# A change to a kernel

A Trainium2 kernel in raw Bass. Each change is traced through the code before it is run; then its result is given, and at the end why.

## The inputs

From the reference program:

~~~python
kernel_name = 'mk_vit_tower_d1_tok_img1024_r4_f1b3a9'
~~~

The reference program's inputs, by name, type and shape:

~~~text
x: float32 [32, 3, 96, 96]
L0_tok_W: float32 [256, 768]
L0_tok_b: float32 [256]
L0_tok_class_token: float32 [1, 1, 256]
L0_tok_pos_embedding: float32 [1, 37, 256]
L0_attn_ln1_w: float32 [256]
L0_attn_ln1_b: float32 [256]
L0_attn_q_w: float32 [256, 256]
L0_attn_q_b: float32 [256]
L0_attn_k_w: float32 [256, 256]
L0_attn_k_b: float32 [256]
L0_attn_v_w: float32 [256, 256]
L0_attn_v_b: float32 [256]
L0_attn_o_w: float32 [256, 256]
L0_attn_o_b: float32 [256]
L0_attn_ln2_w: float32 [256]
L0_attn_ln2_b: float32 [256]
L0_attn_fc_w: float32 [1024, 256]
L0_attn_fc_b: float32 [1024]
L0_attn_proj_w: float32 [256, 1024]
L0_attn_proj_b: float32 [256]
L0_ffn_gate_w: float32 [16, 256]
L0_ffn_Wg: float32 [16, 1024, 256]
L0_ffn_Wu: float32 [16, 1024, 256]
L0_ffn_Wd: float32 [16, 256, 1024]
L0_ffn_Sg: float32 [512, 256]
L0_ffn_Su: float32 [512, 256]
L0_ffn_Sd: float32 [256, 512]
~~~

## The kernel

This version passes the check below. Parts that the changes do not touch are left out, as marked.

~~~python
from contextlib import ExitStack
import numpy as np
import concourse.bass as bass
from concourse import mybir
P = 128
IMAGES, GRID, PATCH_K = 32, 36, 768
SEQ = GRID + 1
T = IMAGES * SEQ
TILES = -(-T // P)
TP = TILES * P
D = 256
KC = D // P
TKC = PATCH_K // P
H, HD = 16, 16
HH = H // 2
MLP = 1024
MC = MLP // P
E = 16
C = int(T * 2.0 / E)
HC = C // 2
HR = -(-HC // 16) * 16
SH = 512
SC = SH // P
ROW = D + E
# ... lines 25 to 27 left out
RBITS = 3
ROUNDS = BITS // RBITS
NOWHERE = 4096.0
# ... lines 31 to 37 stand in the diff
SPLIT = 256.0
XSPLIT = 64.0
# ... lines 40 to 45 stand in the diff
PARTS = (0, 32, 64)
BP = PARTS[-1] + 1
K_ID, K_TRI = 0, P
# ... lines 49 to 52 left out
K_SAME = K_IOTA + HC
# ... lines 54 to 57 left out
F16 = mybir.dt.float16
I32 = mybir.dt.int32
U32 = mybir.dt.uint32
# ... lines 61 to 63 left out
class Step:
    def __init__(self, i, c):
        self.i, self.c, self.par = i, c, c % 2
    @property
    def n(self):
        return self.i * 2 + self.c
    @property
    def half(self):
        return self.i + self.c // 2
    def off(self, k):
        return Step(self.i, self.c + k)
    def times(self, per, plus):
        return self.i * (2 * per) + (self.c * per + plus)
def vit_tower(nc, patches, sel, wtok, base, wqkv, bias, wo, wfc, wproj, cols, gate,
              wsh, wsd, wex, consts, out):
    with ExitStack() as ctx:
        def sb(name, shape, dt=F32):
            return ctx.enter_context(nc.sbuf_tensor(name, shape, dt))
        def sem(name):
            return ctx.enter_context(nc.semaphore(name))
        bank = [ctx.enter_context(nc.psum_tensor(f"bank{n}", [P, 512], F32)) for n in range(8)]
# ... lines 85 to 95 left out
        ps_gate, ps_up, ps_down = (bank[2], bank[5]), (bank[3], bank[6]), (bank[4], bank[7])
        ps_xt, ps_ot = bank[0], bank[1]
        rows = nc.dram_tensor("token_rows", (TP, ROW), F32).ap()
        parts = nc.dram_tensor("bias_parts", (len(PARTS), BIASES), BF16).ap()
        kst = sb("kst", [P, KCOLS])
        ident = kst[:, K_ID:K_ID + P]
# ... lines 102 to 117 left out
        wex_s = [sb(f"wex_s{b}", [P, WEX]) for b in range(2)]
        patch_s = [sb(f"patch_s{b}", [P, TKC, P]) for b in range(2)]
        h_all = sb("h_all", [P, TILES, D])
        x_all = sb("x_all", [P, TILES, D])
# ... lines 122 to 171 left out
        slot = sb("slot", [HC, E, 2], U32)
        gel_sh, up_sh = sb("gel_sh", [P, 512]), sb("up_sh", [P, 512])
        flat3 = lambda t: t[:].rearrange("p k n -> p (k n)")
        hshT = [flat3(wtok_s)[:, 0:TP], flat3(wqkv_s)[:, 0:TP], wex_s[1][:, WGU:WGU + TP], hsh_s[:]]
        as16 = lambda t: flat3(t).bitcast(F16)
        n16 = WGU // HALVES
# ... lines 178 to 193 left out
        for i, t in enumerate(SPLIT_TILES):
            lo = nfc + (len(SPLIT_TILES) + i) * npatch
            patch16[t] = [wex_s[0][:, lo + b * npatch // 2:lo + (b + 1) * npatch // 2].bitcast(F16)
# ... lines 197 to 201 left out
        wfc_raw = wex_s[0][:, 0:nfc]
        wfc16 = [as16(wfc_s)[:, b * nfc:(b + 1) * nfc] for b in range(2)]
        def w16(par, part, piece):
            if par == 0:
                return as16((wfc_s, wproj_s)[part])[:, piece * n16:(piece + 1) * n16]
            if part == 0:
                return as16(wsh_s)[:, piece * n16:(piece + 1) * n16]
# ... lines 209 to 229 stand in the diff
        w_in = {n: sem(f"in_{n}") for n in ("bias", "consts", "tok", "qkv", "o", "proj", "moe")}
        fc_in = [sem(f"fc_in{b}") for b in range(KC)]
        patch_in = [sem(f"patch_in{b}") for b in range(2)]
        first_in = [sem(f"first_in{c}") for c in range(4)]
        late_in = [sem(f"late_in{b}") for b in range(2)]
        raw_in = {t: sem(f"raw_in{t}") for t in SPLIT_TILES}
# ... lines 236 to 242 stand in the diff
        init_out = sem("init_out")
        spare_made, eo_cleared = sem("spare_made"), sem("eo_cleared")
# ... lines 245 to 261 left out
        v_passed, a_passed, p_passed = sem("v_passed"), sem("a_passed"), sem("p_passed")
# ... lines 263 to 275 left out
        slot_copied = sem("slot_copied")
        row_in = [sem(f"row_in{b}") for b in range(2)]
        whi_made, wlo_made = sem("whi_made"), sem("wlo_made")
        xhi_made, xlo_made = sem("xhi_made"), sem("xlo_made")
# ... lines 280 to 288 stand in the diff
        rows_of = lambda t: min(P, T - t * P)
        SHARED = [(lo, m) for lo in range(0, TP, SPAN) for m in range(SC)]
# ... lines 291 to 297 left out
        def _(sp):
# ... lines 299 to 301 left out
            half = TKC // 2
            marks = sel.bitcast(BF16)
            sp.dma_start(base_s[:], base).then_inc(w_in["tok"], 16)
# ... lines 305 to 313 left out
            sp.dma_start(patch_s[1][:, 0:half, :], patches[1, :, 0:half, :]).then_inc(patch_in[1], 16)
# ... lines 315 to 317 left out
            for n, q in enumerate(PARTS):
                sp.dma_start(bias_s[q:q + 1, :], parts[n:n + 1, :]).then_inc(bias_in, 16)
            for k in range(KC):
# ... lines 321 to 327 stand in the diff
                sp.wait_ge(y_made, s.times(1, 1))
                sp.dma_start(rows[bass.ds(s.n * P, P), 0:D], y_s[s.par][:]).then_inc(y_out[s.par], 16)
# ... lines 330 to 343 left out
            load_gu(Step(0, 0), 0)
# ... lines 345 to 350 left out
            load_gu(Step(0, 1), 1)
            sp.wait_ge(scores_made, 1)
            sp.dma_start(rows[:, D:ROW].rearrange("(t p) e -> p t e", p=P), score[:]).then_inc(score_out, 16)
            sp.wait_ge(sd_done, TILES)
            load_dn(Step(0, 1), 1)
            for t in range(0, TILES, 2):
# ... lines 357 to 364 stand in the diff
            next_gu(Step(0, 2))
            with sp.Fori(0, E // 2 - 2) as i:
# ... lines 367 to 373 left out
        def _(gp):
            gp.memset(warm[:], 0.0)
            gp.memset(ones_b[:], 1.0).then_inc(ones_made, 1)
# ... lines 377 to 384 stand in the diff
                gp.wait_ge(p_chain, base_count(1))
                return gp.tensor_tensor(rstd[:, k:k + 1], tmp[:, k:k + 1], nhalf[:], ALU.pow)
            def shift_of(k, t, at):
                gp.wait_ge(p_chain, at(2))
                return gp.tensor_tensor(shift[:, k:k + 1], rstd[:, k:k + 1], less[:, k, t:t + 1], ALU.mult)
# ... lines 390 to 394 left out
            def norm_a(s, at):
# ... lines 396 to 399 left out
                gp.tensor_tensor(tmp[:, 4:5], rstd[:, 0:1], rstd[:, 0:1], ALU.mult).then_inc(p_chain, 1)
                gp.wait_ge(p_chain, at(3))
                gp.tensor_tensor(tmp[:, 5:6], tmp[:, 4:5], spread[:, 0, s.n:s.n + 1], ALU.mult).then_inc(p_chain, 1)
# ... lines 403 to 409 left out
            def rest_of_x2(s):
                gp.wait_ge(x2hi_made, s.times(1, 1))
                gp.tensor_tensor(x2_16[1][:], x2T[:], x2_16[0][:], ALU.subtract).then_inc(x2lo_made, 1)
            def sum_hx(s):
                gp.wait_ge(x1_made, s.times(1, 1))
                gp.wait_ge(h2_made, s.times(1, 0))
                gp.tensor_tensor(hx[:], h_all[:, s.n, :], x_all[:, s.n, :], ALU.add).then_inc(hx_made, 1)
            count = 0
            def after(n):
                nonlocal count
                count += n
                base = count - n
# ... lines 422 to 438 left out
            rest_of_x2(Step(0, TILES - 1))
            sum_hx(Step(0, TILES - 1))
# ... lines 441 to 462 stand in the diff
                    gather(s.off(2), False)
                for k in range(2):
# ... lines 465 to 467 left out
            for j in range(EARLY, len(SHARED)):
                lo, m = SHARED[j]
                n = width(lo)
                gp.wait_ge(sup_made, j - EARLY + 1)
                gp.tensor_tensor(hshT[m][:, lo:lo + n], up_sh[:, (j % 2) * SPAN:(j % 2) * SPAN + n],
                                 gel_sh[:, (j % 2) * SPAN:(j % 2) * SPAN + n], ALU.mult).then_inc(phid_made, 1)
# ... lines 474 to 486 left out
            gp.wait_ge(scattered, 32 * E)
        @block.scalar
        def _(act):
# ... lines 490 to 498 left out
            act.dma_start(ident, consts[:, K_ID:K_TRI]).then_inc(w_in["consts"], 16)
# ... lines 500 to 507 left out
            def squares(k, t, src, done):
                nonlocal means
                means += 1
                act.sem_inc(a_passed, 1)
                act.activation(less[:, k, t:t + 1], total[:, k, t:t + 1], ACT.Copy, scale=-1 / D).then_inc(mean_made, 1)
                act.wait_ge(mean_made, means)
                act.sem_inc(a_passed, 1)
                act.activation(beside[:], src, ACT.Square, bias=less[:, k, t:t + 1],
                               accum_out=spread[:, k, t:t + 1]).then_inc(done, 1)
            def copy_h(s):
                act.wait_ge(tok_done, s.times(1, 1))
                act.activation(h_all[:, s.n, :], ps_tok(s.n)[:, 0:D], ACT.Copy,
                               scale=1 / (SPLIT * PSPLIT) if s.n in SPLIT_TILES else 1.0,
# ... lines 521 to 551 left out
            def affine(dst, src, col, w, b):
                for k in range(KC):
                    last = act.activation(dst[:, k, :], src[:, k * P:(k + 1) * P], ACT.Identity,
                                          scale=col[:, w + k:w + k + 1], bias=col[:, b + k:b + k + 1])
# ... lines 556 to 559 left out
            def negate_qk(s):
                act.wait_ge(qk_done, s.times(1, 1))
                act.wait_ge(qk_made, s.times(1, 0))
                act.activation(neg[:], ps_qk[:], ACT.Relu, scale=-1.0).then_inc(neg_made, 1)
            def exp_qk(s):
                act.wait_ge(neg_made, s.times(1, 1))
                act.activation(expo[:], neg[:], ACT.Exp, scale=-1.0).then_inc(exp_made, 1)
            def copy_v(s):
                act.wait_ge(v_done, s.times(1, 1))
                act.activation(vx[s.par][:].rearrange("p j e -> p (j e)"), ps_v[:, 0:D], ACT.Copy).then_inc(v_made, 1)
            def turn_attn(s):
                act.wait_ge(num_done, s.times(2, 2))
                act.activation(attnT[:].rearrange("p k t -> p (k t)"), ps_at, ACT.Copy).then_inc(attnT_made, 1)
            def turn_x2(s):
# ... lines 574 to 576 left out
                act.activation(x2_16[0][:], x2T[:], ACT.Copy).then_inc(x2hi_made, 1)
# ... lines 578 to 585 left out
            def turn_y(s):
                act.wait_ge(y_turned, s.times(1, 1))
                act.activation(yT[:, :, bass.ds(s.n * P, P)], ps_y.rearrange("p (k t) -> p k t", k=KC),
                               ACT.Copy).then_inc(yT_made, 1)
            def halve_tok():
                for c in range(3):
                    act.wait_ge(first_in[c], 16 if c == 2 else 32)
                    part = slice(c * CHUNK, (c + 1) * CHUNK)
                    act.activation(wtok16[0][:, part, :], wtok_s[:, part, :], ACT.Copy, scale=SPLIT).then_inc(tokhi_made, 1)
            halve_tok()
            act.wait_ge(w_in["consts"], 32)
            act.activation(col2[:], colc[:, COL_LN2W:COL_LN2W + 2 * KC], ACT.Copy, scale=XSPLIT).then_inc(col2_made, 1)
# ... lines 598 to 610 left out
            def gelu_shared(j):
# ... lines 612 to 616 left out
                n = width(SHARED[j][0])
                act.activation(gel_sh[:, (j % 2) * SPAN:(j % 2) * SPAN + n], ps_shared(j)[:, 0:n],
# ... lines 619 to 628 stand in the diff
                    turn_attn(s.off(-1))
                if t >= 2:
# ... lines 631 to 696 left out
            split_w(Step(0, 0), range(6, HALVES))
            for b in range(len(ps_scoreT)):
                act.wait_ge(score_turned, b + 1)
                lo = b * 512
                n = min(512, T - lo)
                act.activation(scoreT[:, lo:lo + n], ps_scoreT[b][:, 0:n], ACT.Copy).then_inc(scoreT_made, 1)
            for j in range(EARLY, len(SHARED)):
                gelu_shared(j)
                n = width(SHARED[j][0])
                act.activation(up_sh[:, (j % 2) * SPAN:(j % 2) * SPAN + n], ps_shared(j)[:, SPAN:SPAN + n], ACT.Copy,
                               scale=1 / (SPLIT * XSPLIT)).then_inc(sup_made, 1)
            act.wait_ge(gef_made, 2)
            for b in range(2):
# ... lines 710 to 717 stand in the diff
                act.wait_ge(egu_done, s.times(PAIRS, p + 1))
                act.activation(gel[p % 2], ps_gate[p % 2][:, 0:2 * C], ACT.Gelu,
                               scale=1 / SPLIT ** 2).then_inc(egel_made, 1)
# ... lines 721 to 746 stand in the diff
            hi = base16[0:BASE]
            ve.tensor_copy(hi, base_s[:]).then_inc(base_made, 1)
            ve.wait_ge(base_made, 1)
            ve.tensor_tensor(base_rest, base_s[:], hi, ALU.subtract).then_inc(base_made, 1)
# ... lines 751 to 753 left out
            ve.tensor_tensor(base_rest, base_rest, base_part[:, 1, :], ALU.subtract).then_inc(base_made, 1)
# ... lines 755 to 759 left out
            for n in range(len(PARTS)):
                ve.tensor_copy(bpart[:, n, :], src[:]).then_inc(bias_made, 1)
                step += 1
                if n < len(PARTS) - 1:
                    ve.wait_ge(bias_made, step)
                    ve.tensor_tensor(brest[:], src[:], bpart[:, n, :], ALU.subtract).then_inc(bias_made, 1)
# ... lines 766 to 768 left out
            def rest_of_tok():
                for c in range(3):
                    ve.wait_ge(tokhi_made, c + 1)
                    part = slice(c * CHUNK, (c + 1) * CHUNK)
                    ve.scalar_tensor_tensor(wtok16[1][:, part, :], wtok_s[:, part, :], SPLIT, wtok16[0][:, part, :],
                                            ALU.mult, ALU.subtract).then_inc(toklo_made, 1)
            def halve_patch(t):
                ve.wait_ge(raw_in[t], 16)
                ve.tensor_scalar(patch16[t][0], raw_patch[t], PSPLIT, None, ALU.mult).then_inc(phi_made, 1)
                ve.wait_ge(phi_made, t - 1)
                ve.scalar_tensor_tensor(patch16[t][1], raw_patch[t], PSPLIT, patch16[t][0], ALU.mult, ALU.subtract).then_inc(plo_made, 1)
            def first_shift():
# ... lines 781 to 783 left out
                ve.tensor_scalar(one(tmp, 0), squares, 1 / D, EPS, ALU.mult, ALU.add).then_inc(var_made, 1)
                ve.wait_ge(root_made, 1)
                ve.scalar_tensor_tensor(one(tmp, 4), one(rstd, 0), one(rstd, 0), squares, ALU.mult, ALU.mult).then_inc(v_passed, 1)
                ve.tensor_tensor(one(shift, 0), one(rstd, 0), less[:, 0, 0:1], ALU.mult).then_inc(a_shift, 1)
                ve.wait_ge(v_passed, 1)
                ve.tensor_scalar(one(tmp, 5), one(tmp, 4), 1 / D, EPS, ALU.mult, ALU.add).then_inc(var_made, 1)
# ... lines 790 to 793 left out
            for k in range(KC):
                part = slice(k * MLP, (k + 1) * MLP)
                ve.wait_ge(fc_in[k], 16)
                ve.tensor_scalar(wfc16[0][:, part], wfc_raw[:, part], SPLIT, None, ALU.mult).then_inc(fchi_made, 1)
                ve.wait_ge(fchi_made, k + 1)
                ve.scalar_tensor_tensor(wfc16[1][:, part], wfc_raw[:, part], SPLIT, wfc16[0][:, part],
                                        ALU.mult, ALU.subtract).then_inc(fclo_made, 1)
            def cast_marks():
                ve.wait_ge(rest_in, 16)
                ve.tensor_copy(iota_b[:], kst[:, K_IOTA:K_IOTA + HC]).then_inc(v_passed, 1)
# ... lines 804 to 833 left out
            def shared_hidden(j):
                lo, m = SHARED[j]
                ve.wait_ge(sgel_made, j + 1)
                n = width(lo)
                ve.scalar_tensor_tensor(hshT[m][:, lo:lo + n], ps_shared(j)[:, SPAN:SPAN + n], 1.0 if j < RAW else 1 / (SPLIT * XSPLIT),
                                        gel_sh[:, (j % 2) * SPAN:(j % 2) * SPAN + n], ALU.mult, ALU.mult).then_inc(shid_made, 1)
            def halve_shared():
                ve.wait_ge(w_in["moe"], 48)
                ve.tensor_scalar(wsh16[0], wsh_raw, SPLIT, None, ALU.mult).then_inc(wsh_halved, 1)
                ve.wait_ge(wsh_halved, 1)
                ve.scalar_tensor_tensor(wsh16[1], wsh_raw, SPLIT, wsh16[0], ALU.mult, ALU.subtract).then_inc(wsh_halved, 1)
            halved = 0
            def halve_y(lo, hi):
# ... lines 847 to 850 left out
                for s in range(lo, hi):
                    halved += 1
                    ve.tensor_scalar(y16[:, s, 0], y[:, s - lo], XSPLIT, None, ALU.mult).then_inc(y_halved, 1)
                for s in range(lo, hi):
                    ve.wait_ge(y_halved, halved)
                    ve.scalar_tensor_tensor(y16[:, s, 1], y[:, s - lo], XSPLIT, y16[:, s, 0], ALU.mult, ALU.subtract).then_inc(y_halved, 1)
                halved += hi - lo
            chain = 0
            def after(n):
                nonlocal chain
                chain += n
                base = chain - n
                return lambda k: base + k
            def turn(t):
                s = Step(0, t)
                mine, other = prod[s.par], prod[1 - s.par]
# ... lines 867 to 886 left out
                v_product(s, 0, mine, scaled)
# ... lines 888 to 893 left out
                turn(t)
            def split_w(s, pieces):
# ... lines 896 to 903 stand in the diff
            halve_y(0, 3)
            cast_marks()
# ... lines 906 to 910 left out
            split_w(Step(0, 0), range(0, 3))
            shared_hidden(2)
            split_w(Step(0, 0), range(3, 6))
# ... lines 914 to 922 left out
            ve.tensor_tensor(score[:], lg, mx[:].unsqueeze(2).to_broadcast([P, TILES, E]), ALU.subtract).then_inc(centred, 1)
# ... lines 924 to 926 left out
            for lo in range(0, TILES, 4):
                hi = min(lo + 4, TILES)
                by = [P, hi - lo, WAYS, E]
                ve.tensor_tensor(ways[:, lo:hi], score[:, lo:hi].unsqueeze(2).to_broadcast(by),
                                 sums[:, lo:hi].unsqueeze(2).unsqueeze(3).to_broadcast(by), ALU.mult).then_inc(ways_made, 1)
# ... lines 932 to 935 left out
            ve.memset(cand, 0)
            link(ve.tensor_copy(thr, step[:, 0:1]))
# ... lines 938 to 944 stand in the diff
                ve.tensor_tensor(h_all[0:n, t, :], ps_sd[t % 8][0:n], h_all[0:n, t, :], ALU.add).then_inc(init_made, 1)
            ve.wait_ge(scoreT_made, len(ps_scoreT))
            for r in range(ROUNDS):
                bit = BITS - RBITS * (r + 1)
                link(ve.tensor_scalar(judged, scoreT, thr.bitcast(F32), None, ALU.is_ge, ALU.add, accum_out=tally[:]))
                ve.tensor_scalar(enough[:], tally[:], C - 0.5, None, ALU.is_ge).then_inc(cmp_made, 1)
# ... lines 951 to 956 left out
                with nc.allow_low_precision(reason="0 to 7 times a power of two: exact in float32, then cast to its integer"):
                    link(ve.tensor_scalar(gain, ps_count[:, 0:1], -1.0, float(1 << bit), ALU.add, ALU.mult))
# ... lines 959 to 976 left out
            ve.tensor_scalar(gef[:, 1], pos[:], float(HC) - 0.5, None, ALU.is_gt).then_inc(gef_made, 1)
            ve.tensor_scalar(gef[:, 0], pos[:], float(HC) - 0.5, None, ALU.is_lt).then_inc(gef_made, 1)
# ... lines 979 to 981 left out
            for b in range(2):
                last = ve.tensor_tensor(digits[:, :, :, b], gef[:, b], chunk, ALU.mult)
            last.then_inc(digits_made, 1)
            iota = iota_b[:].unsqueeze(1).unsqueeze(1).to_broadcast([P, TILES, 2, HC])
            def hot(q):
                if q == 2:
                    ve.wait_ge(slot0_done, 2)
                elif q > 2:
                    ve.wait_ge(slots_done, q - 2)
                a = pos_b[:, :, 2 * q:2 * q + 2].unsqueeze(3).to_broadcast([P, TILES, 2, HC])
                ve.tensor_tensor(onehot[q % 2], a, iota, ALU.is_equal).then_inc(hot_made, 1)
            def hot0(e):
                a = pos_b[:, :, e:e + 1].to_broadcast([P, TILES, HC])
                ve.tensor_tensor(onehot[0][:, :, e, :], a, iota_b[:].unsqueeze(1).to_broadcast([P, TILES, HC]),
                                 ALU.is_equal).then_inc(hot0_made, 1)
            def token0(e):
                ve.wait_ge(slot0_done, e + 1)
                f = slotf[:, e, :]
                ve.tensor_copy(f, ps_slot[0:HC, 4 * e:4 * e + 4]).then_inc(slot0_made, 1)
                ve.wait_ge(slot0_made, e + 1)
                link(ve.scalar_tensor_tensor(slot[:, e, :], f[:, 0:2], float(P), f[:, 2:4], ALU.mult, ALU.add))
            def tokens(q):
                ve.wait_ge(slots_done, q)
                f = slotf[:, 2 * q:2 * q + 2, :]
                ve.tensor_copy(f.rearrange("p e k -> p (e k)"), ps_slot[0:HC, 8 * q:8 * q + 8]).then_inc(slots_made, 1)
# ... lines 1007 to 1018 stand in the diff
            shared_out(0)
            shared_out(1)
            token0(1)
            copy_slot(Step(0, 1))
            split_w(Step(0, 0), (7,))
            for t in range(2, 8):
                shared_out(t)
            hot(1)
            split_x(Step(0, 0))
            shared_out(8)
            shared_out(9)
# ... lines 1030 to 1071 stand in the diff
                expert(Step(i, FOUND_LATE), False, False)
                expert(Step(i, FOUND_LATE + 1), False, False)
# ... lines 1074 to 1080 stand in the diff
                for k in range(KC):
                    last = pe.transpose(dst[:, k * P:(k + 1) * P], src[:, k * P:(k + 1) * P], ident)
                last.then_inc(done, 1)
            def add_bias(dst, lo, n):
                pe.matmul(dst[:, 0:n], ones_b[0:BP, :], bias_s[:, lo:lo + n], start=True, stop=False)
# ... lines 1086 to 1182 left out
            def shared_gate_up(j):
                lo, m = SHARED[j]
# ... lines 1185 to 1334 left out
            pe.transpose(ps_count[:, P:P + E], cand[0:E].bitcast(F32).to_broadcast([E, P]), ident[0:E, 0:E]).then_inc(cut_turned, 1)
# ... lines 1336 to 1355 left out
            def slots(q):
# ... lines 1357 to 1360 left out
                for e in (2 * q, 2 * q + 1):
                    for t in range(TILES):
                        last = pe.matmul(ps_slot[0:HC, 4 * e:4 * e + 4], onehot[q % 2][:, t, e % 2, :], digits[:, t, e, :],
# ... lines 1364 to 1372 left out
            def turn_x(s):
                pe.wait_ge(row_in[s.par], s.half * 32 + 32)
# ... lines 1375 to 1388 stand in the diff
                for w, dst in ((0, ps_gate), (KC, ps_up)):
                    for x in range(2):
                        m = 2 * p + x
                        products = [(k, a, b) for k in range(KC) for a, b in ((0, 0), (0, 1), (1, 0))]
                        for n, (k, a, b) in enumerate(products):
                            piece, lo = divmod((w + k) * MLP + m * P, n16)
                            last = pe.matmul(dst[p % 2][:, x * C:(x + 1) * C], w16(s.par, a, piece)[:, lo:lo + P],
                                             x16[s.par][b][:, k, :], start=(n == 0), stop=(n == len(products) - 1))
                last.then_inc(egu_done, 1)
# ... lines 1398 to 1409 stand in the diff
                pe.wait_ge(eoT_made, s.times(1, 1))
                if not (isinstance(s.n, int) and s.n == 0):
                    pe.wait_ge(eo_made, s.times(2, 0))
                for b in range(2):
                    for k in range(KC):
                        last = pe.transpose(ps_ot[0:HC, b * D + k * P:b * D + (k + 1) * P], eoT[:, k, b * HC:(b + 1) * HC], ident)
                last.then_inc(e_turned, 1)
            def expert(s, first, last, q=None):
                gate_up(s, 0)
                if first:
                    pe.wait_ge(init_made, TILES)
                else:
                    down(s.off(-1), PAIRS - 1)
                gate_up(s, 1)
                if not first:
                    turn_eo(s.off(-1))
                if q is not None:
                    pe.wait_ge(xhi_made, s.times(1, 1))
                    slots(q)
                down(s, 0)
                gate_up(s, 2)
                if not last:
                    if q is not None:
                        pe.wait_ge(slots_made, q)
                    turn_x(s.off(1))
                down(s, 1)
                gate_up(s, 3)
                down(s, 2)
# ... lines 1438 to 1446 left out
def _lay_out(inp):
# ... lines 1448 to 1458 left out
    in_halves = np.isin(np.arange(TP) // P, SPLIT_TILES)
# ... lines 1460 to 1506 left out
~~~

## The check

Each version is built for the chip and then run in the instruction-level simulator with its race detector on. The run must end, and the outputs must be finite and agree with the reference within bounds. A version can fail by a data race, a semaphore race, a deadlock, NaN or inf, wrong values, a read of memory that it has not written, or a refusal by the build. The simulator fills memory that was never written with NaN and refuses most reads of bytes that still belong to an earlier tile.

## Change 1, to the kernel above

~~~diff
--- before.py
+++ after.py
@@ -31,7 +31,7 @@
 PAIRS = MC // 2
 WGU = 2 * KC * MLP
 WEX = WGU + MC * D
-SCRATCH = max(H * D, (2 * KC + 4 + MC + KC + 2 * KC) * C + 4 * D)
+SCRATCH = max(H * D, (2 * KC + 4 + MC + KC + 4) * C + 4 * D)
 EPS = 1e-5
 WARM = 14
 CHUNK = TKC // 3
@@ -40,6 +40,14 @@
 PSPLIT = 16.0
 SPLIT_TILES = range(2, 4)
 HALVES = 8
+HSPLIT = 4.0
+DSCALE = HSPLIT * SPLIT
+PIECES = (0, 2, 4, 6, 1, 3, 5, 7)
+FOUND_LATE = 7
+def in_halves(n):
+    return (0,) if isinstance(n, int) and n < FOUND_LATE else (0, 1)
+def halved(n):
+    return sum(len(in_halves(k)) for k in range(n))
 COL_LN1W, COL_LN1B, COL_LN2W, COL_LN2B, COL_FCB = 0, 2, 4, 6, 8
 COLS = 16
 B_QKV, B_O, B_PROJ, BIASES = 0, 3 * D, 4 * D, 5 * D
@@ -209,21 +217,22 @@
             if piece < 6:
                 return as16(wtok_s)[:, piece * n16:(piece + 1) * n16]
             return as16(wqkv_s)[:, (piece - 6) * n16:(piece - 5) * n16]
-        slot_g = [sb(f"slot_g{b}_{k}", [HR, 1], U32) for b in range(2) for k in range(2)]
-        slot_s = [sb(f"slot_s{b}_{k}", [HR, 1], U32) for b in range(2) for k in range(2)]
+        slot_g = [sb(f"slot_g{b}", [HR, 2], U32) for b in range(2)]
+        slot_s = [sb(f"slot_s{b}", [HR, 2], U32) for b in range(2)]
         assert T + 2 * (HR - HC) <= TP
-        weight = [sb(f"weight{b}_{k}", [HC, 1]) for b in range(2) for k in range(2)]
-        xg = [sb(f"xg{b}_{k}", [HR, ROW]) for b in range(2) for k in range(2)]
+        weight = [sb(f"weight{b}", [HC, 2]) for b in range(2)]
+        xg = [sb(f"xg{b}", [HR, 2, ROW]) for b in range(2)]
         taken = 0
         def part(n):
             nonlocal taken
             taken += n
             assert taken <= SCRATCH
             return scratch[:, taken - n:taken]
-        xgT = [part(KC * C).rearrange("p (k c) -> p k c", k=KC) for _ in range(2)]
         x16 = [[part(KC * C // 2).bitcast(F16).rearrange("p (k c) -> p k c", k=KC) for _ in range(2)] for _ in range(2)]
         gel = [part(2 * C) for _ in range(2)]
         hexT = part(MC * C).rearrange("p (m c) -> p m c", m=MC)
+        h16 = [[part(C).bitcast(F16).rearrange("p (m c) -> p m c", m=2) for _ in range(2)] for _ in range(2)]
+        d16 = [[flat3(x_all)[:, (2 * i + b) * D:(2 * i + b + 1) * D].bitcast(F16) for b in range(2)] for i in range(2)]
         eoT = part(KC * C).rearrange("p (k c) -> p k c", k=KC)
         eo_all = part(4 * D)[0:HR]
         eo = [eo_all[:, n * D:(n + 1) * D] for n in range(4)]
@@ -236,7 +245,7 @@
         base_made, base_in, marks_in = sem("base_made"), sem("base_in"), [sem(f"marks_in{b}") for b in range(2)]
         tokhi_made, toklo_made, phi_made, plo_made = sem("tokhi_made"), sem("toklo_made"), sem("phi_made"), sem("plo_made")
         rest_in, var_made, root_made = sem("rest_in"), sem("var_made"), sem("root_made")
-        gu_in = [sem(f"gu_in{b}") for b in range(2)]
+        gu_in = [[sem(f"gu_in{b}{h}") for h in range(2)] for b in range(2)]
         dn_in = [sem(f"dn_in{b}") for b in range(2)]
         y_out = [sem(f"y_out{b}") for b in range(2)]
         score_out = sem("score_out")
@@ -280,9 +289,12 @@
         x_turned, xgT_made = sem("x_turned"), sem("xgT_made")
         egu_done, egel_made, ehid_made = sem("egu_done"), sem("egel_made"), sem("ehid_made")
         down_done, eoT_made, e_turned, eo_made = sem("down_done"), sem("eoT_made"), sem("e_turned"), sem("eo_made")
-        scattered, weight_made = sem("scattered"), sem("weight_made")
-        FOUND_LATE = 7
-        BESIDE_PAIR = (range(0, 3), range(3, 6), range(6, 8), ())
+        scattered, weight_made, place_made = sem("scattered"), sem("weight_made"), sem("place_made")
+        dhi_made, dlo_made, hhi_made, hlo_made = sem("dhi_made"), sem("dlo_made"), sem("hhi_made"), sem("hlo_made")
+        def halves_by(s, i):
+            if isinstance(s.n, int) and s.n <= FOUND_LATE:
+                return halved(s.n) + i
+            return s.times(len(in_halves(None)), halved(FOUND_LATE) - len(in_halves(None)) * FOUND_LATE + i)
         block = ctx.enter_context(nc.Block())
         SPAN = 2 * P
         width = lambda lo: min(SPAN, T - lo)
@@ -321,7 +333,11 @@
                 sp.dma_start(wfc_raw[:, k * MLP:(k + 1) * MLP], wfc[:, k, :]).then_inc(fc_in[k], 16)
             sp.dma_start(sel16[:, 2 * P:TP], marks[:, 2 * P:TP]).then_inc(marks_in[1], 16)
             def load_gu(s, e):
-                sp.dma_start(wex_s[s.par][:, 0:WGU], wex[e, :, 0:WGU]).then_inc(gu_in[s.par], 16)
+                for h in range(2):
+                    load_half_gu(s, e, h)
+            def load_half_gu(s, e, h):
+                mine = lambda ap: ap.rearrange("p (n h c) -> p h n c", h=2, c=n16)[:, h]
+                sp.dma_start(mine(wex_s[s.par][:, 0:WGU]), mine(wex[e, :, 0:WGU])).then_inc(gu_in[s.par][h], 16)
             def load_dn(s, e):
                 sp.dma_start(wex_s[s.par][:, WGU:WEX], wex[e, :, WGU:WEX]).then_inc(dn_in[s.par], 16)
             def store_y(s):
@@ -357,8 +373,9 @@
                 sp.wait_ge(init_made, t + 2)
                 sp.dma_start(out[t * P:(t + 2) * P, :].rearrange("(t p) d -> p t d", p=P), h_all[:, t:t + 2, :]).then_inc(init_out, 16)
             def next_gu(s):
-                sp.wait_ge(wlo_made, s.times(HALVES, -HALVES))
-                load_gu(s, s.n)
+                for h in range(2):
+                    sp.wait_ge(wlo_made, s.times(HALVES, (h - 3) * HALVES // 2))
+                    load_half_gu(s, s.n, h)
             def next_dn(s):
                 sp.wait_ge(down_done, s.times(1, -1))
                 load_dn(s, s.n)
@@ -377,8 +394,8 @@
             gp.memset(nhalf[:], -0.5)
             gp.memset(bias_s[:], 0.0).then_inc(ones_made, 1)
             gp.wait_ge(ones_made, 2)
-            for n, idx in enumerate(slot_g + slot_s):
-                gp.iota(idx[:], [[0, 1]], base=T - HC + (n % 2) * (HR - HC), channel_multiplier=1).then_inc(spare_made, 1)
+            for idx in slot_g + slot_s:
+                gp.iota(idx[:], [[HR - HC, 2]], base=T - HC, channel_multiplier=1).then_inc(spare_made, 1)
             def inverse_root(k, squares, base_count):
                 gp.sem_inc(p_passed, 1)
                 gp.tensor_scalar(tmp[:, k:k + 1], squares, 1 / D, EPS, ALU.mult, ALU.add).then_inc(p_chain, 1)
@@ -441,22 +458,21 @@
             norm_f(Step(0, TILES - 2), after(2))
             norm_f(Step(0, TILES - 1), after(2))
             def gather(s, first):
-                gp.wait_ge(slot_copied, s.times(2, 2))
+                gp.wait_ge(slot_copied, s.times(1, 1))
                 if not first:
                     gp.wait_ge(x_turned, s.times(1, -1))
-                    gp.wait_ge(weight_made, s.times(2, -2))
+                    gp.wait_ge(weight_made, s.times(1, -1))
                 for k in range(2):
-                    b = 2 * s.par + k
                     gp.sem_inc(p_passed, 1)
-                    gp.indirect_dma_start(xg[b][:], None, rows, bass.IndirectOffsetOnAxis(slot_g[b][:], 0))\
+                    gp.indirect_dma_start(xg[s.par][:, k, :], None, rows, bass.IndirectOffsetOnAxis(slot_g[s.par][:, k:k + 1], 0))\
                       .then_inc(row_in[s.par], 16)
             def scatter(s, k):
-                b = 2 * s.par + k
+                gp.wait_ge(place_made, s.times(1, 1))
                 gp.wait_ge(eo_made, s.times(2, 1 + k))
                 if not (isinstance(s.n, int) and s.n == 0):
                     gp.wait_ge(scattered, s.times(32, 0))
                 gp.sem_inc(p_passed, 1)
-                gp.indirect_dma_start(out, bass.IndirectOffsetOnAxis(slot_s[b][:], 0), eo[b], None,
+                gp.indirect_dma_start(out, bass.IndirectOffsetOnAxis(slot_s[s.par][:, k:k + 1], 0), eo[2 * s.par + k], None,
                                       compute_op=ALU.add).then_inc(scattered, 16)
             def turn_rows(s, last):
                 if not last:
@@ -619,10 +635,11 @@
                                ACT.Gelu, scale=1.0 if j < RAW else 1 / (SPLIT * XSPLIT)).then_inc(sgel_made, 1)
             def split_w(s, pieces):
                 for n in pieces:
-                    if n == 0:
-                        act.wait_ge(gu_in[s.par], s.half * 16 + 16)
+                    if n % (HALVES // 2) == 0:
+                        act.wait_ge(gu_in[s.par][2 * n // HALVES], s.half * 16 + 16)
                         act.sem_inc(a_passed, 1)
-                    act.activation(w16(s.par, 0, n), wex_s[s.par][:, n * n16:(n + 1) * n16], ACT.Copy, scale=SPLIT).then_inc(whi_made, 1)
+                    act.activation(w16(s.par, 0, PIECES[n]), wex_s[s.par][:, PIECES[n] * n16:(PIECES[n] + 1) * n16],
+                                   ACT.Copy, scale=SPLIT).then_inc(whi_made, 1)
             def turn(t, soon=(), late_on=()):
                 s = Step(0, t)
                 if t >= 1:
@@ -710,8 +727,6 @@
                 act.activation(digits[:, :, :, 2 + b], gef[:, b], ACT.Copy, scale=kst[:, K_PART:K_PART + 1]).then_inc(part_made, 1)
             def turn_x(s):
                 act.wait_ge(x_turned, s.times(1, 1))
-                act.activation(xgT[s.par].rearrange("p k c -> p (k c)"), ps_xt[:, 0:KC * C],
-                               ACT.Copy, scale=SPLIT).then_inc(xgT_made, 1)
                 act.activation(x16[s.par][0].rearrange("p k c -> p (k c)"), ps_xt[:, 0:KC * C],
                                ACT.Copy, scale=SPLIT).then_inc(xhi_made, 1)
             def gelu_e(s, p):
@@ -721,26 +736,59 @@
             def copy_eoT(s):
                 act.wait_ge(down_done, s.times(1, 1))
                 for k in range(KC):
-                    last = act.activation(eoT[:, k, :], ps_down[k][:, 0:C], ACT.Copy)
+                    last = act.activation(eoT[:, k, :], ps_down[k][:, 0:C], ACT.Copy, scale=1 / DSCALE)
                 last.then_inc(eoT_made, 1)
+            def halve_down(s):
+                act.wait_ge(dn_in[s.par], s.half * 16 + 16)
+                for i, p in enumerate(in_halves(s.n)):
+                    act.sem_inc(a_passed, 1)
+                    act.activation(d16[i][0], wex_s[s.par][:, WGU + p * 2 * D:WGU + (p + 1) * 2 * D], ACT.Copy,
+                                   scale=SPLIT).then_inc(dhi_made, 1)
+            def halve_hidden(s, p):
+                if p in in_halves(s.n):
+                    i = in_halves(s.n).index(p)
+                    act.wait_ge(ehid_made, s.times(PAIRS, p + 1))
+                    act.activation(h16[i][0], hexT[:, 2 * p:2 * p + 2, :], ACT.Copy).then_inc(hhi_made, 1)
+            def weigh(s):
+                if not (isinstance(s.n, int) and s.n < 2):
+                    act.wait_ge(scattered, s.times(32, -32))
+                act.wait_ge(e_turned, s.times(1, 1))
+                act.wait_ge(weight_made, s.times(1, 1))
+                for k in range(2):
+                    act.sem_inc(a_passed, 1)
+                    act.activation(eo[2 * s.par + k][0:HC], ps_ot[0:HC, k * D:(k + 1) * D], ACT.Copy,
+                                   scale=weight[s.par][:, k:k + 1]).then_inc(eo_made, 1)
             def expert(s, first, last):
+                split = lambda *pieces: split_w(s.off(1), () if last else pieces)
+                halve_down(s)
                 gelu_e(s, 0)
+                split(0)
+                halve_hidden(s, 0)
                 if not first:
                     copy_eoT(s.off(-1))
-                for p in range(PAIRS):
-                    if p:
-                        gelu_e(s, p)
-                    if p == 2 and not last:
-                        turn_x(s.off(1))
-                    if not last:
-                        split_w(s.off(1), BESIDE_PAIR[p])
+                split(1)
+                gelu_e(s, 1)
+                split(2)
+                halve_hidden(s, 1)
+                split(3)
+                if not first:
+                    weigh(s.off(-1))
+                split(4)
+                gelu_e(s, 2)
+                if not last:
+                    turn_x(s.off(1))
+                split(5, 6, 7)
+                gelu_e(s, 3)
             turn_x(Step(0, 0))
             expert(Step(0, 0), True, False)
-            with act.Fori(0, E // 2 - 1) as i:
-                expert(Step(i, 1), False, False)
-                expert(Step(i, 2), False, False)
+            for n in range(1, FOUND_LATE):
+                expert(Step(0, n), False, False)
+            with act.Fori(0, (E - 1 - FOUND_LATE) // 2) as i:
+                expert(Step(i, FOUND_LATE), False, False)
+                expert(Step(i, FOUND_LATE + 1), False, False)
             expert(Step(0, E - 1), False, True)
             copy_eoT(Step(0, E - 1))
+            weigh(Step(0, E - 1))
         @block.vector
         def _(ve):
             ve.wait_ge(w_in["tok"], 16)
@@ -896,8 +944,8 @@
                 for n in pieces:
                     ve.wait_ge(whi_made, s.times(HALVES, n + 1))
                     ve.sem_inc(v_passed, 1)
-                    ve.scalar_tensor_tensor(w16(s.par, 1, n), wex_s[s.par][:, n * n16:(n + 1) * n16], SPLIT, w16(s.par, 0, n),
-                                            ALU.mult, ALU.subtract).then_inc(wlo_made, 1)
+                    ve.scalar_tensor_tensor(w16(s.par, 1, PIECES[n]), wex_s[s.par][:, PIECES[n] * n16:(PIECES[n] + 1) * n16], SPLIT,
+                                            w16(s.par, 0, PIECES[n]), ALU.mult, ALU.subtract).then_inc(wlo_made, 1)
             s9 = Step(0, TILES - 1)
             add_mlp(s9.off(-2))
             halve_shared()
@@ -938,7 +986,8 @@
             halve_y(4, 5)
             def split_x(s):
                 ve.wait_ge(xhi_made, s.times(1, 1))
-                ve.tensor_tensor(x16[s.par][1], xgT[s.par], x16[s.par][0], ALU.subtract).then_inc(xlo_made, 1)
+                ve.scalar_tensor_tensor(x16[s.par][1].rearrange("p k c -> p (k c)"), ps_xt[:, 0:KC * C], SPLIT,
+                                        x16[s.par][0].rearrange("p k c -> p (k c)"), ALU.mult, ALU.subtract).then_inc(xlo_made, 1)
             def shared_out(t):
                 ve.wait_ge(sd_done, (t | 1) + 1)
                 n = rows_of(t)
@@ -1007,12 +1056,11 @@
                 ve.wait_ge(slots_made, q)
                 link(ve.scalar_tensor_tensor(slot[:, 2 * q:2 * q + 2, :], f[:, :, 0:2], float(P), f[:, :, 2:4], ALU.mult, ALU.add))
             def copy_slot(s):
-                for k in range(2):
-                    ve.tensor_copy(slot_g[2 * s.par + k][0:HC], slot[:, s.n, k:k + 1]).then_inc(slot_copied, 1)
+                ve.tensor_copy(slot_g[s.par][0:HC], slot[:, s.n, :]).then_inc(slot_copied, 1)
             hot0(0)
             split_w(Step(0, 0), (6,))
             token0(0)
-            ve.wait_ge(spare_made, 8)
+            ve.wait_ge(spare_made, 4)
             ve.wait_ge(eo_cleared, 1)
             copy_slot(Step(0, 0))
             hot0(1)
@@ -1030,42 +1078,54 @@
             def hidden(s, p):
                 ve.wait_ge(egel_made, s.times(PAIRS, p + 1))
                 ve.scalar_tensor_tensor(hexT[:, 2 * p:2 * p + 2, :].rearrange("p m c -> p (m c)"), ps_up[p % 2][:, 0:2 * C],
-                                        1 / SPLIT ** 2, gel[p % 2], ALU.mult, ALU.mult).then_inc(ehid_made, 1)
+                                        (HSPLIT if p in in_halves(s.n) else DSCALE) / SPLIT ** 2, gel[p % 2],
+                                        ALU.mult, ALU.mult).then_inc(ehid_made, 1)
             def take_weight(s):
                 if not (isinstance(s.n, int) and s.n < 2):
                     ve.wait_ge(eo_made, s.times(2, -2))
                 ve.wait_ge(row_in[s.par], s.half * 32 + 32)
-                for k in range(2):
-                    ve.tensor_copy(weight[2 * s.par + k][:], xg[2 * s.par + k][0:HC, bass.ds(s.n + D, 1)]).then_inc(weight_made, 1)
-            def weigh(s):
+                ve.tensor_copy(weight[s.par][:].unsqueeze(2), xg[s.par][0:HC, :, bass.ds(s.n + D, 1)]).then_inc(weight_made, 1)
+            def place(s):
                 if not (isinstance(s.n, int) and s.n < 2):
                     ve.wait_ge(scattered, s.times(32, -32))
-                for k in range(2):
-                    ve.tensor_copy(slot_s[2 * s.par + k][0:HC], slot[:, s.n, k:k + 1])
-                ve.wait_ge(e_turned, s.times(1, 1))
-                ve.wait_ge(weight_made, s.times(2, 2))
-                for k in range(2):
-                    ve.tensor_scalar(eo[2 * s.par + k][0:HC], ps_ot[0:HC, k * D:(k + 1) * D],
-                                     weight[2 * s.par + k][:], None, ALU.mult).then_inc(eo_made, 1)
+                ve.tensor_copy(slot_s[s.par][0:HC], slot[:, s.n, :]).then_inc(place_made, 1)
+            def rest_of_down(s):
+                for i, p in enumerate(in_halves(s.n)):
+                    ve.wait_ge(dhi_made, halves_by(s, i + 1))
+                    ve.sem_inc(v_passed, 1)
+                    ve.scalar_tensor_tensor(d16[i][1], wex_s[s.par][:, WGU + p * 2 * D:WGU + (p + 1) * 2 * D], SPLIT, d16[i][0],
+                                            ALU.mult, ALU.subtract).then_inc(dlo_made, 1)
+            def rest_of_hidden(s, p):
+                if p in in_halves(s.n):
+                    i = in_halves(s.n).index(p)
+                    ve.wait_ge(hhi_made, halves_by(s, i + 1))
+                    ve.tensor_tensor(h16[i][1], hexT[:, 2 * p:2 * p + 2, :], h16[i][0], ALU.subtract).then_inc(hlo_made, 1)
             def expert(s, first, last, q=None):
                 nxt = not isinstance(s.n, int) or s.n < E - 1
+                split = lambda *pieces: split_w(s.off(1), pieces if nxt else ())
+                rest_of_down(s)
+                hidden(s, 0)
                 take_weight(s)
-                if not last and not first:
+                if not last:
                     copy_slot(s.off(2))
-                for p in range(PAIRS):
-                    hidden(s, p)
-                    if p == 1 and not first:
-                        weigh(s.off(-1))
-                    if p == 2 and nxt:
-                        split_x(s.off(1))
-                    if nxt:
-                        split_w(s.off(1), BESIDE_PAIR[p])
-                    if p == 0 and q is not None:
-                        tokens(q)
-                        if first:
-                            copy_slot(s.off(2))
-                    if p == PAIRS - 1 and q is not None and q < E // 2 - 1:
-                        hot(q + 1)
+                split(0)
+                rest_of_hidden(s, 0)
+                split(1)
+                hidden(s, 1)
+                if not first:
+                    place(s.off(-1))
+                split(2)
+                rest_of_hidden(s, 1)
+                if q is not None:
+                    tokens(q)
+                split(3, 4)
+                hidden(s, 2)
+                if nxt:
+                    split_x(s.off(1))
+                split(5, 6, 7)
+                hidden(s, 3)
+                if q is not None and q < E // 2 - 1:
+                    hot(q + 1)
             for e in range(FOUND_LATE):
                 expert(Step(0, e), e == 0, False, E // 2 - FOUND_LATE + e)
             with ve.Fori(0, (E - 3 - FOUND_LATE) // 2) as i:
@@ -1074,7 +1134,7 @@
             expert(Step(0, E - 3), False, False)
             expert(Step(0, E - 2), False, True)
             expert(Step(0, E - 1), False, True)
-            weigh(Step(0, E - 1))
+            place(Step(0, E - 1))
         @block.tensor
         def _(pe):
             def turn_two(dst, src, done):
@@ -1375,14 +1435,15 @@
                 for b in range(2):
                     for k in range(KC):
                         last = pe.transpose(ps_xt[:, k * C + b * HC:k * C + (b + 1) * HC],
-                                            xg[2 * s.par + b][0:HC, k * P:(k + 1) * P], ident[0:HC, 0:HC])
+                                            xg[s.par][0:HC, b, k * P:(k + 1) * P], ident[0:HC, 0:HC])
                 last.then_inc(x_turned, 1)
             pe.wait_ge(slot0_made, 2)
             turn_x(Step(0, 0))
             fill(downs, 4 * TILES - 27)
             def gate_up(s, p):
+                if p % 2 == 0:
+                    pe.wait_ge(wlo_made, s.times(HALVES, HALVES // 2 if p == 0 else HALVES))
                 if p == 0:
-                    pe.wait_ge(wlo_made, s.times(HALVES, HALVES))
                     pe.wait_ge(xlo_made, s.times(1, 1))
                 if not (isinstance(s.n, int) and s.n == 0 and p < 2):
                     pe.wait_ge(ehid_made, s.times(PAIRS, p - 1))
@@ -1398,12 +1459,26 @@
             def down(s, p):
                 if p == 0:
                     pe.wait_ge(dn_in[s.par], s.half * 16 + 16)
-                pe.wait_ge(ehid_made, s.times(PAIRS, p + 1))
-                for m in (2 * p, 2 * p + 1):
-                    for k in range(KC):
-                        lo = WGU + m * D + k * P
-                        last = pe.matmul(ps_down[k][:, 0:C], wex_s[s.par][:, lo:lo + P], hexT[:, m, :],
-                                         start=(m == 0), stop=(m == MC - 1))
+                if p in in_halves(s.n):
+                    i = in_halves(s.n).index(p)
+                    pe.wait_ge(dlo_made, halves_by(s, i + 1))
+                    pe.wait_ge(hhi_made, halves_by(s, i + 1))
+                    for b in range(2):
+                        if b:
+                            pe.wait_ge(hlo_made, halves_by(s, i + 1))
+                        for x in range(2):
+                            for k in range(KC):
+                                for a in range(2 - b):
+                                    lo = x * D + k * P
+                                    last = pe.matmul(ps_down[k][:, 0:C], d16[i][a][:, lo:lo + P], h16[i][b][:, x, :],
+                                                     start=(p == x == a == b == 0), stop=False)
+                else:
+                    pe.wait_ge(ehid_made, s.times(PAIRS, p + 1))
+                    for m in (2 * p, 2 * p + 1):
+                        for k in range(KC):
+                            lo = WGU + m * D + k * P
+                            last = pe.matmul(ps_down[k][:, 0:C], wex_s[s.par][:, lo:lo + P], hexT[:, m, :],
+                                             start=(m == 0), stop=(m == MC - 1))
                 if p == PAIRS - 1:
                     last.then_inc(down_done, 1)
             def turn_eo(s):
~~~

### Trace

1. Hunks in order.
 - `SCRATCH`: the last term goes from `2 * KC + 2 * KC` parts to `KC + 4`. New `HSPLIT`, `DSCALE`, `PIECES`, `in_halves`, `halved`.
 - Buffers: `slot_g`, `slot_s`, `weight`, `xg` merge pairs into one tile per parity; `xgT` goes; `h16` and `d16` (inside `x_all`) arrive.
 - Semaphores: `gu_in` becomes 2x2; `place_made`, `dhi_made`, `dlo_made`, `hhi_made`, `hlo_made` are new, and so is the function `halves_by`.
 - Sync: loads and `next_gu` by halves.
 - GpSimd: iota, `gather`, `scatter` on merged tiles.
 - ScalarE: `split_w` in `PIECES` order, `turn_x` loses `xgT`, new `halve_down`, `halve_hidden`, `weigh`, reordered `expert`.
 - VectorE: `split_x` from `ps_xt` (bank 0), one-copy `copy_slot`, `place`, `rest_of_down`, `rest_of_hidden`, reordered `expert`.
 - TensorE: `gate_up` waits by halves, `down` with fp16 products.

2. Constants: T = 32*37 = 1184, TILES = 10, C = 148, HC = 74, HR = 80. SCRATCH = max(4096, 22*148 + 1024) = 4280 words. Taken: x16 4C, gel 4C, hexT 8C, h16 4C, eoT 2C, eo 4D, which is 22C + 1024 = 4280. `assert taken <= SCRATCH` holds exactly.

3. Names: does `halved = 0` in the vector block shadow the function `halved`? `halves_by` is defined in `vit_tower`, outside that block, so its lookup finds the module function. `in_halves` in `_lay_out` is local to that function. No clash.

4. `halves_by`: n = 3 gives 3 + i, n = 7 gives 7 + i. For later n, `times(2, 7 - 14 + i)` = 2n - 7 + i: n = 8 gives 9 + i and n = 15 gives 23 + i. Increments: seven experts of one, then two each, so 9 come before n = 8 and 23 before n = 15. The counts agree, for loop steps as well.

5. Load halves: WGU = 4096, n16 = 512, so h = 0 holds pieces 0, 2, 4, 6, which `PIECES` puts first. `gate_up` p = 0 uses m = 0, 1, where `divmod((w + k) * 1024 + m * 128, 512)` yields even pieces, covered by four `wlo_made`. p = 2 uses m = 4, 5, odd pieces, covered by all eight. `next_gu` waits 8n - 12 and 8n - 8: exactly the two halves of expert n - 2. This closes.

6. Iota: `[[HR - HC, 2]]`, base 1110, gives rows 74..79 the values 1184..1189 and 1190..1195 in the two columns, inside 1280 rows. Four tiles give four increments, and `ve.wait_ge(spare_made, 4)` matches. `copy_slot` now increments once per expert and `gather` waits `s.times(1, 1)`.

7. `xgT_made` loses its only printed incrementer. Does a printed wait need it? `turn_x` on TensorE waits only `row_in`; `split_x` waits `xhi_made`. None printed does; several ranges are left out. Reuse of `ps_xt` is held because TensorE passes `gate_up(s, 0)`, with `xlo_made` at n + 1, before `turn_x(s.off(1))`.

8. Scales: split pairs give hexT a factor 4 and the weights 256, the raw pairs DSCALE = 1024 on hexT; both sum to 1024, removed by `scale=1 / DSCALE`. Consistent within one PSUM group.

9. Vector `expert`, first trip: `expert(Step(0, 0), True, False, q)` with q = 16//2 - 7 + 0 = 1. The order is `rest_of_down(0)`, `hidden(0, 0)`, `take_weight(0)`, then `if not last: copy_slot(s.off(2))`, which reads `slot[:, 2, :]`. Who writes `slot[:, 2, :]` before that read?

10. Writers of `slot` printed: `token0(e)` writes `slot[:, e, :]`, called for e = 0 and 1; `tokens(q)` writes `slot[:, 2 * q:2 * q + 2, :]`, so expert 2 comes from `tokens(1)`. The vector program from `hot0(0)` through `shared_out(9)` is fully printed and holds no `tokens` call. `tokens(1)` first occurs in expert 0 itself, behind `rest_of_hidden(s, 1)`, well after the copy. The old code had `if not last and not first` at the early place, and after `tokens(q)` a special `if first: copy_slot(s.off(2))`. The change drops both the exclusion and the late copy.

11. Could program order be saved by a wait? `copy_slot` has none; the tile `slot` is an own `sb("slot", [HC, E, 2], U32)`, and no printed instruction fills it beforehand. Left-out lines before `tokens` is defined could only hold a fill of `slot`, and none is shown. A fill would in any case give a placeholder, not expert 2's tokens.

12. Does execution reach it? `rest_of_down(0)` needs `dhi_made` 1, from ScalarE `halve_down(0)` behind `turn_x(0)`. `hidden(0, 0)` needs `gate_up(0, 0)`, whose eight `wlo_made` and `xlo_made` are issued by VectorE before the expert loop. `take_weight(0)` needs `row_in[0]` at 32, from gathers fed by `copy_slot(0)`. All precede, so the read is certain on every schedule.

13. Are later experts affected? Expert 1 copies slot 3 (from `tokens(1)`), expert 2 copies slot 4 from `tokens(2)` in expert 1, expert 4 copies slot 6 from `tokens(3)` in expert 2. Only n = 2 is early. The bad copy would otherwise hand `slot_g[0]` NaN bits as row indices to `gather(Step(0, 2))`, an access out of bounds.

14. Remaining places, briefly. `d16` overlays `x_all`; one printed reader, `sum_hx`, runs on GpSimd before the gathers that ScalarE's `x_turned` wait follows. ScalarE `weigh` waits `scattered`, `e_turned` and `weight_made`, and reads bank 1. VectorE's `split_x` has one PSUM tensor input, which is the most the Trainium skill's PSUM page allows. Nothing here is met before step 10.

15. Ranking: the read of `slot[:, 2, :]` before `tokens(1)` writes it comes first and is certain. Forecast: the simulator stops on a read of memory never written, or on the out-of-bounds gather that follows from it. A wrong-values ending would need a hidden fill of `slot`.

Verdict before the run: it reads memory that it has not written, or goes out of bounds (chance of passing: 4 in 100).

### Result

The version read memory that it had not written, or went out of bounds.

~~~text
RuntimeError: Attempt to read data for sbuf tensor slot (id: 81) accessed memory that's uninitialized
~~~

## Trying a fix

Steps 9 and 10 found this fault: the message names `slot`, and expert 0's `copy_slot(s.off(2))` reads column 2 before `tokens(1)` fills it. The repair can restore `not first` at the early copy and copy directly after `tokens(q)` when `first` holds, keeping one copy per expert.

~~~diff
--- before.py
+++ after.py
@@ -1107,5 +1107,5 @@
                 hidden(s, 0)
                 take_weight(s)
-                if not last:
+                if not last and not first:
                     copy_slot(s.off(2))
                 split(0)
@@ -1119,4 +1119,6 @@
                 if q is not None:
                     tokens(q)
+                    if first:
+                        copy_slot(s.off(2))
                 split(3, 4)
                 hidden(s, 2)
~~~

`tokens(1)` now writes columns 2 and 3 before expert 0 copies column 2, and `slot_copied` still rises once per expert, so `gather` keeps its count of 3 for expert 2. `take_weight` has already waited for the gather that read `slot_g[0]`. TensorE issues `slots(1)` before anything that needs expert 2's rows, so no cycle appears. The remaining risk is a fault behind this one, likely in the `x_all` overlay or in the reordered experts. Chance of passing: 75 in 100.

The patched version passed the check.

The run confirms that the order of `tokens(1)` and the copy for expert 2 was the fault, and that the overlay and reordering named as risks do not fail this check; the patched version was not run on a chip. The patch cures the fault. It gives up the early copy in expert 0 alone; later trips keep it. The two hunks were not tested apart. The try rests in part on left-out lines: the definition of `link`, which closes `tokens`, and TensorE's calls of `expert` with their `q` are not printed, so that the write of `slot` is complete before the copy, and the place of `slots(1)`, are borne out by the passing run and not by the printed code.

## Why change 1 failed

The code's own rule decides: a copy of expert n+2's tokens must follow the call that writes them. On one in-order engine no other instruction stream supplies that order. The original kernel kept it with the exclusion of `first` at the early place and a late copy for that trip.

A chip would be harmed by the code as written: `copy_slot` increments `slot_copied` regardless, so `gather(Step(0, 2))` would take row indices from bytes that do not hold expert 2's tokens (not run).

The trace in hindsight. Steps 9 and 10 decided it. Two side statements are false. Step 1, "the last term goes from `2 * KC + 2 * KC` parts to `KC + 4`": in the diff `KC` stands before and after, and only `2 * KC` becomes `4`; both are 4, so SCRATCH stays 4280. Step 12, "whose eight `wlo_made`": `gate_up(s, 0)` of expert 0 waits for 4, as step 5 has it; reachability is unaffected. Step 11 left open a fill of `slot` in unprinted lines; the failing run settles that the bytes read were not written. Step 7 (waits on `xgT_made`) and step 14 (readers of `x_all`) rested partly on left-out lines; the patched version keeps both edits and passes the check. Step 14's "Nothing here is met before step 10" can hold of faults only: `split_x(Step(0, 0))` precedes the expert loop, and `rest_of_down(0)`, which precedes the copy, waits for the first write of `d16`.

To carry over. When a reordering lets the first trip of a software pipeline share the steady-state place of a prefetch copy, check by hand that the entry copied ahead has been written by then, by an earlier call or by a write that a wait there covers. A dropped `first` exception often marks the trip where producer and copy sit in the same body.
